# A change to a kernel

A Trainium2 kernel in raw Bass. Each change is traced through the code before it is run; then its result is given, and at the end why.

## The inputs

From the reference program:

~~~python
kernel_name = 'mk_pixart_seq_d2_seqx_r8_2d73e1'
~~~

The reference program's inputs, by name, type and shape:

~~~text
x: float32 [2, 512, 128]
cond_1024: float32 [2, 128]
ctx_1024: float32 [2, 77, 128]
L0_xcond_W_mod: float32 [128, 768]
L0_xcond_b_mod: float32 [768]
L0_xcond_W_qkv: float32 [128, 384]
L0_xcond_b_qkv: float32 [384]
L0_xcond_W_proj: float32 [128, 128]
L0_xcond_b_proj: float32 [128]
L0_xcond_W_qc: float32 [128, 128]
L0_xcond_b_qc: float32 [128]
L0_xcond_W_kvc: float32 [128, 256]
L0_xcond_b_kvc: float32 [256]
L0_xcond_W_cproj: float32 [128, 128]
L0_xcond_b_cproj: float32 [128]
L0_xcond_W_mlp1: float32 [128, 512]
L0_xcond_b_mlp1: float32 [512]
L0_xcond_W_mlp2: float32 [512, 128]
L0_xcond_b_mlp2: float32 [128]
L1_xcond_w_ada: float32 [128, 1152]
L1_xcond_b_ada: float32 [1152]
L1_xcond_w_qkv: float32 [128, 384]
L1_xcond_b_qkv: float32 [384]
L1_xcond_w_so: float32 [128, 128]
L1_xcond_b_so: float32 [128]
L1_xcond_w_q: float32 [128, 128]
L1_xcond_b_q: float32 [128]
L1_xcond_w_kv: float32 [128, 256]
L1_xcond_b_kv: float32 [256]
L1_xcond_w_co: float32 [128, 128]
L1_xcond_b_co: float32 [128]
L1_xcond_w_m1: float32 [128, 1024]
L1_xcond_b_m1: float32 [1024]
L1_xcond_w_m2: float32 [512, 128]
L1_xcond_b_m2: float32 [128]
~~~

## The kernel

This version passes the check below. Parts that the changes do not touch are left out, as marked.

~~~python
from contextlib import ExitStack
import numpy as np
import concourse.bass as bass
from concourse import mybir
ALU = mybir.AluOpType
ACT = mybir.ActivationFunctionType
F32 = mybir.dt.float32
BF16 = mybir.dt.bfloat16
AX_X = mybir.AxisListType.X
B, N, C, S = 2, 512, 128, 77
H, D = 16, 8
P = 128
NT = N // P
# ... lines 14 to 18 left out
G = 4
NG = H // G
HH = 8
HEADS = B * H
UNITS = B * NG * NT
LOOK = G + 3
STEPS = HEADS + LOOK + 2
T_OUT = UNITS // B + LOOK + 2
# ... lines 27 to 39 left out
SLOTS, DV = 16, D + 1
# ... lines 41 to 56 left out
OUTS = [("wproj", 1, 1, (0, 2)), ("wcproj", 1, 3, None), ("wmlp2", NC_, 4, (0, 5)),
        ("wso", 1, 6, (1, 2)), ("wco", 1, 8, (1, 5)), ("wm2", NC_, 9, (1, 8))]
GATES = [(0, 2), (0, 5), (1, 2), (1, 5), (1, 8)]
def rooms_in_turns():
# ... lines 61 to 74 left out
    use("X0", "rows", "q")
    use("X1", "rows", "k")
    use("M0", "qkv", 0, 0, "q")
    use("M1", "qkv", 0, 0, "k")
    for layer in range(2):
        if layer == 1:
            for b in range(B):
# ... lines 82 to 90 left out
                use("M1", "mT", 1, b)
        if layer == 0:
            for t in range(STEPS):
                j = t - LOOK - 1
                for q in range(NT):
                    if t < HEADS:
                        use("Y", "max", t, q)
                    if q < 2 and 0 <= t - LOOK < UNITS:
                        use("W", "sT", 0, t - LOOK, q)
                    if q == 1 and t % G == 0 and 1 <= t // G <= B * NG:
                        use("Y", "mT", 0, t // G - 1)
# ... lines 102 to 163 left out
def build(nc, ins, out):
    with ExitStack() as ctx:
        def sb(name, shape, dt=F32):
            return ctx.enter_context(nc.sbuf_tensor(name, shape, dt))
# ... lines 168 to 185 left out
        def filled(ins_, *key):
            ins_.then_inc(full[TURN[key][0]], 1)
        def read_room(eng, *key):
            r, t = TURN[key]
            eng.wait_ge(full[r], t + 1)
            return room(*key)
        def freed(ins_, *key):
            ins_.then_inc(free[TURN[key][0]], 1)
# ... lines 194 to 196 left out
        def wait_read(eng, *key):
            r, t = TURN[key]
            eng.wait_ge(free[r], t + 1)
# ... lines 200 to 212 left out
        for name, width in (("wqkv0", 3 * C), ("wproj", C), ("wqc0", C), ("wkv0", 2 * C),
                            ("wcproj", C), ("wmlp1", HID), ("wmlp2", NC_ * C),
                            ("wqkv1", 3 * C), ("wso", C), ("wqc1", C), ("wkv1", 2 * C),
                            ("wco", C), ("wm1", 2 * HID), ("wm2", NC_ * C)):
            W[name] = sb(name, [P, width])
        wqk = sb("wqk", [P, 2 * C])
        wrows = sb("wrows", [P, 2, NQ, QUAD])
        mneg0 = sb("mneg0", [G * NT, P])
        left = sb("left", [P, 2, HH * S])
        pr = sb("pr", [P, 2, HH * S])
        wqkF = left[:, :, :].rearrange("p k n -> p (k n)")[:, 0:2 * NQ * P]            .rearrange("p (n c j e) -> p n c j e", n=2, c=NQ, j=NQ)
        vecsF = pr[0:NV, 0, 0:NQ * P].rearrange("r (c j e) -> r c j e", c=NQ, j=NQ)
        colsF = sb("colsF", [P, NQ, NV])
        wide = sb("wide", [P, len(WIDE), C])
        gates = sb("gates", [P, len(GATES) * B, C])
        gw = {}
        gb = sb("gb", [P, len(OUTS), B, C])
        for o, (name, chunks, _, gate) in enumerate(OUTS):
            for b in range(B):
                gw[o, b] = sb(f"gw{o}", [P, chunks * C]) if gate and b else W[name]
# ... lines 233 to 239 stand in the diff
        silu2 = sb("silu2", [P, B])
        silu_c = sb("silu_c", [P, B])
        mod = [sb(f"mod{l}", [P, MODS[l], B]) for l in range(2)]
        stats = sb("stats", [P, B, NT, 6])
        mv = sb("mv", [P, B, NT, 2])
        vareps = sb("vareps", [P, B, NT])
        rstd = sb("rstd", [P, B, NT])
        cstats = sb("cstats", [S, B, 6])
        cmv = sb("cmv", [S, B, 2])
        cve = sb("cve", [S, B])
        crstd = sb("crstd", [S, B])
        chat = sb("chat", [S, B, C])
        ctxT = sb("ctxT", [P, 2, B * S])
        kcT = sb("kcT", [P, 2, B, S])
        kblk = sb("kblk", [P, B, H, S])
        vc = sb("vc", [S, 2, B, H, DV])
# ... lines 256 to 258 left out
        kf = xhat[:, :, :, :].rearrange("p b i c -> p b (i c)")
        res = sb("res", [P, B, 2, N])
        qp = sb("qp", [P, B, 3, N], BF16)
        kp = sb("kp", [P, B, 3, N], BF16)
        oraw = qp[:, :, :, :].rearrange("p b j t -> p (b j t)").bitcast(F32)[:, 0:2 * N]\
            .rearrange("p (k t) -> p k t", k=2)
        QS = [sb(f"QS{b}", [P, H, N], BF16) for b in range(B)]
        KS = [sb(f"KS{b}", [P, H, N], BF16) for b in range(B)]
        Q0, K0 = [QS[0][:, 2 * n:2 * n + 2, :].rearrange("p h t -> p (h t)").bitcast(F32) for n in range(2)]
        QF, KF = [KS[n][:, :, :].rearrange("p h t -> p (h t)").bitcast(F32)
                  .rearrange("p (b c t) -> p b c t", b=B, c=NQ) for n in range(2)]
        V = sb("V", [P, B, NT, H, DV])
        old = QS[1][:, :, :].rearrange("p h t -> p (h t)").bitcast(F32)
        VW = old[:, 0:B * NT * H * 2 * DV].rearrange("p (b i h w e) -> p b i h w e", b=B, i=NT, h=H, w=2)
        ow = [part.rearrange("p (i w c) -> p i w c", i=NT, w=2)
              for part in (old[0:WIN, 3 * N * 2:3 * N * 2 + 2 * N],
                           kp[:, :, :, :].rearrange("p b j t -> p (b j t)").bitcast(F32)[0:WIN, 0:2 * N])]
# ... lines 276 to 282 stand in the diff
        pcT = [big[0:S, :, :].rearrange("p k (h t) -> p k h t", h=H),
               QS[0][0:S, :, :].rearrange("p h t -> p (h t)").bitcast(F32).rearrange("p (k h t) -> p k h t", k=2, h=H)]
        gT = big[:, :, :].rearrange("p b (c t) -> p b c t", c=NC_)
        rden = sb("rden", [P, 2, SLOTS])
        rdenw = sb("rdenw", [WIN, 2, H, 2])
        o = res[:, :, 0, :].rearrange("p b (i c) -> p b i c", c=C)
        oT = res[:, :, 1, :]
        cmax = sb("cmax", [P, 2, HH])
        sc = gates[:, :, :].rearrange("p (k n) c -> p k (n c)", k=2)[:, :, 0:HH * S]
        top = sb("top", [P, 2, HH, 16])
        diff = early1[:, :].rearrange("p (k n) -> p k n", k=2)
        taken = early0[:, :].rearrange("p (k n) -> p k n", k=2)
        sa = [[qf[:, b, :], kf[:, b, :]] for b in range(B)]
        scr_q = nc.dram_tensor("scr_q", [B, 3 * D, H * N], BF16, kind="Internal").ap()
        scr_k = nc.dram_tensor("scr_k", [B, 5, D, H * N], BF16, kind="Internal").ap()
        s_x = each("x_loaded")
        s_vecs = sem("vecs_loaded")
# ... lines 300 to 331 left out
        s_stack = [each(f"stack_loaded{b}_", NG) for b in range(B)]
        s_ms = sem("max_split_steps")
        s_mrow = [sem("max_rows_loaded_a"), sem("max_rows_loaded_b")]
# ... lines 335 to 354 left out
        groups = [(b, g) for b in range(B) for g in range(NG)]
# ... lines 356 to 361 left out
        def load_w(eng, name, key):
            src = ins[key]
            dst = W[name][:, :]
            if src.shape[0] != P:
                src = src.rearrange("(c p) n -> p c n", p=P)
                dst = dst.rearrange("p (c n) -> p c n", n=C)
            eng.dma_start(dst, src).then_inc(s_w[name], 16)
# ... lines 369 to 373 left out
        def load_wide(eng, *rows):
            for n in rows:
                name, r = WIDE[n]
                src = ins[name[:2] + "_xcond" + name[2:]].rearrange("(r c) -> r c", c=C)[r:r + 1, :]
                eng.dma_start(wide[:, n, :], src.broadcast_to([P, C])).then_inc(s_wide, 16)
        def parts_to_scratch(sp, b):
            sp.wait_ge(s_parts[b], 2)
            sp.dma_start(scr_q[b].rearrange("(j d) (h t) -> (d h) j t", j=3, h=H),
                         qp[:, b, :, :]).then_inc(s_scr[b], 16)
            for first, n in ((0, 3), (3, 2)):
                sp.dma_start(scr_k[b, first:first + n].rearrange("i d (h t) -> (d h) i t", h=H),
                             kp[:, b, 0:n, :]).then_inc(s_scr[b], 16)
        def stacks(sp, b, *gs):
            sp.wait_ge(s_scr[b], 48)
            for g in gs:
                w = G * N
                rows = scr_q[b][:, g * w:(g + 1) * w]
                sp.dma_start(QS[b][0:ROWS, G * g:G * (g + 1), :].rearrange("r h t -> r (h t)"),
                             bass.AP(rows.tensor, rows.offset, [[H * N, 3 * D], [0, 3], [1, w]])
                             ).then_inc(s_stack[b][g], 16)
                rows = scr_k[b].rearrange("p d n -> (p d) n")[0:3 * D, g * w:(g + 1) * w]
                sp.dma_start(KS[b][0:ROWS, G * g:G * (g + 1), :].rearrange("r h t -> r (h t)"),
                             bass.AP(rows.tensor, rows.offset, [[H * N, 3 * D], [D * H * N, 3], [1, w]])
                             ).then_inc(s_stack[b][g], 16)
        def max_rows(sp, b, h0, nh, k, slot, sem_, done):
            sp.wait_ge(s_ms, done)
            n = nh * NT
            for j in range(3):
                sp.dma_start(QS[b][ROWS + j:ROWS + j + 1, h0:h0 + nh, :].rearrange("j h (i t) -> j (h i) t", t=P),
                             mparts[0:n, slot, j, :]).then_inc(sem_, 16)
        def window_max_rows(sp, b):
            wait_read(sp, "mT", 1, b)
            for j in range(NQ):
                sp.dma_start(QF[QUAD * j + D:QUAD * j + DV, b, :, :].rearrange("o c (i t) -> o (c i) t", t=P),
                             mneg[H * j:H * (j + 1), b, :]).then_inc(s_mwrow[b], 16)
        def pv_done(eng, k):
            n, kt = divmod(k, NT)
            if kt == NT - 1:
                wait_full(eng, "pv", 0, n)
            else:
                eng.wait_ge(s_pvd, n * (NT - 1) + kt + 1)
        def constant_rows(sp, b):
# ... lines 416 to 422 stand in the diff
            for j in range(G):
                sp.dma_start(Q0[QUAD * j + D:QUAD * j + DV, :].rearrange("o (i t) -> o i t", t=P),
                             mneg0[NT * j:NT * (j + 1), :]).then_inc(s_mrow0, 16)
        @block.sync
        def _(sp):
            load_x(sp, 0)
            load_w(sp, "wmod0", "L0_xcond_W_mod")
            load_w(sp, "wqkv0", "L0_xcond_W_qkv")
            load_x(sp, 1)
            sp.dma_start(ctxt[:, :, :], ins["ctx_1024"].rearrange("b s c -> s b c")).then_inc(s_ctx, 16)
            load_w(sp, "wkv0", "L0_xcond_W_kvc")
            load_w(sp, "wkv1", "L1_xcond_w_kv")
            load_w(sp, "wmod1", "L1_xcond_w_ada")
            parts_to_scratch(sp, 0)
            stacks(sp, 0, 1, 2, 3)
            constant_rows(sp, 0)
            load_w(sp, "wproj", "L0_xcond_W_proj")
            first_max_rows(sp)
            parts_to_scratch(sp, 1)
            for name, key in (("wqc0", "W_qc"), ("wcproj", "W_cproj"), ("wmlp1", "W_mlp1"), ("wmlp2", "W_mlp2")):
                load_w(sp, name, "L0_xcond_" + key)
            stacks(sp, 1, 0)
            constant_rows(sp, 1)
            for n, (b, g) in enumerate(groups):
                if n:
                    max_rows(sp, b, G * g, G, n, n % 2, s_mrow[n % 2], 3 * n)
                if 0 < n < NG:
                    stacks(sp, 1, n)
                if n == 1:
                    for name, key in (("wqkv1", "w_qkv"), ("wso", "w_so"), ("wqc1", "w_q"), ("wco", "w_co"),
                                      ("wm1", "w_m1"), ("wm2", "w_m2")):
                        load_w(sp, name, "L1_xcond_" + key)
            for b in range(B):
                window_max_rows(sp, b)
            for b in range(B):
                wait_read(sp, "out", 5, b)
                sp.dma_start(out[b, SHIFT:SHIFT + (NT - 1) * P, :].rearrange("(i p) c -> p i c", p=P),
                             x[:, b, 0:NT - 1, :]).then_inc(s_out, 16)
                sp.dma_start(out[b, SHIFT + (NT - 1) * P:N, :], x[0:P - SHIFT, b, NT - 1, :]).then_inc(s_out, 16)
                sp.dma_start(out[b, 0:SHIFT, :], x[P - SHIFT:P, b, NT - 1, :]).then_inc(s_out, 16)
            sp.wait_ge(s_out, 16 * 3 * B)
        @block.gpsimd
        def _(pool):
            pool.memset(ident[:, :], 0.0).then_inc(s_const, 1)
            pool.memset(mask16[:, :], 1.0).then_inc(s_const, 1)
            pool.wait_ge(s_const, 2)
            pool.affine_select(out=ident[:, :], in_=ident[:, :], compare_op=ALU.not_equal, fill=1.0, base=0,
                               pattern=[[-1, P]], channel_multiplier=1).then_inc(s_ident, 1)
            load_vecs(pool, s_vecs1, *(name for name in VECS if name[:2] == "L1"))
            pool.memset(wrows[:, :, :, D:QUAD], 0.0).then_inc(s_wrows, 1)
            pool.affine_select(out=mask16[:, :], in_=mask16[:, :], compare_op=ALU.is_ge, fill=0.0, base=0,
                               pattern=[[-D, H]], channel_multiplier=1).then_inc(s_const, 1)
            pool.wait_ge(s_const, 3)
            pool.affine_select(out=mask16[:, :], in_=mask16[:, :], compare_op=ALU.is_ge, fill=0.0, base=D - 1,
                               pattern=[[D, H]], channel_multiplier=-1).then_inc(s_const, 1)
            def more_consts():
                pool.memset(krow[:, :], 1.0).then_inc(s_const, 1)
                pool.memset(V[:, :, :, :, D:DV], 1.0).then_inc(s_ones, 1)
                pool.memset(vc[:, :, :, :, D:DV], 1.0).then_inc(s_ones, 1)
            def first_rows():
                pool.wait_ge(s_w["wqkv0"], 16)
                for n in range(2):
                    pool.tensor_copy(wrows[:, n, :, 0:D], W["wqkv0"][:, n * C:n * C + G * D]
# ... lines 486 to 489 left out
            def permute_qk():
                pool.wait_ge(s_w["wqkv0"], 16)
                for n in range(2):
                    pool.tensor_copy(wqk[:, n * C:(n + 1) * C].rearrange("p (d h) -> p d h", h=H),
                                     W["wqkv0"][:, n * C:(n + 1) * C].rearrange("p (h d) -> p d h", d=D))\
                        .then_inc(s_wqk, 1)
            def spread_qk():
                pool.wait_ge(s_w["wqkv1"], 16)
                for n in range(2):
                    pool.memset(wqkF[:, n, :, :, D:QUAD], 0.0).then_inc(s_wqk, 1)
                    pool.tensor_copy(wqkF[:, n, :, :, 0:D], W["wqkv1"][:, n * C:(n + 1) * C]
                                     .rearrange("p (c j d) -> p c j d", c=NQ, j=NQ)).then_inc(s_wqk, 1)
            def window_v_blanks():
                pool.wait_ge(s_blank, 3)
                pool.tensor_copy(VW.rearrange("p b i h w e -> p (b i h) (w e)"),
                                 blank[:, :].unsqueeze(1).broadcast_to([P, B * NT * H, 2 * DV])).then_inc(s_vwz, 1)
            def split_k(b):
                wait_read(pool, "qkv", 0, b, "k")
                pool.tensor_tensor(res[:, b, 1, :], kf[:, b, :], kp[:, b, 0, :], ALU.subtract).then_inc(s_kres[b], 1)
                pool.wait_ge(s_qhi[b], 1)
                pool.tensor_tensor(res[:, b, 0, :], qf[:, b, :], qp[:, b, 0, :], ALU.subtract).then_inc(s_qres[b], 1)
                pool.wait_ge(s_kmid[b], 1)
                pool.tensor_tensor(kp[:, b, 2, :], res[:, b, 1, :], kp[:, b, 1, :], ALU.subtract)\
                    .then_inc(s_parts[b], 1)
# ... lines 514 to 519 stand in the diff
                    for b in reversed(range(B)):
                        if gate:
                            gk = GATES.index(gate) * B + b
                            wait_read(pool, "gates", gk // 4)
                            if b == 0:
                                pool.wait_ge(s_gw[n], chunks + 1)
                            for c in range(chunks):
                                pool.tensor_tensor(gw[n, b][:, c * C:(c + 1) * C], W[name][:, c * C:(c + 1) * C],
                                                   gates[:, gk, :], ALU.mult).then_inc(s_gw[n], 1)
                            pool.wait_ge(s_wide, 16 * len(WIDE))
                            pool.tensor_tensor(gb[:, n, b, :], wide[:, row, :], gates[:, gk, :], ALU.mult)\
                                .then_inc(s_gw[n], 1)
                        else:
                            pool.wait_ge(s_wide, 16 * len(WIDE))
                            pool.tensor_copy(gb[:, n, b, :], wide[:, row, :]).then_inc(s_gw[n], 1)
            def gw_done(n):
                return B * (OUTS[n][1] * (1 if OUTS[n][3] else 0) + 1)
            def add_bias(n, b):
                pool.wait_ge(s_gw[n], gw_done(n))
                pool.wait_ge(s_hat[b], n + 1)
                pool.tensor_tensor(x[:, b, :, :], x[:, b, :, :],
                                   gb[:, n, b, :].unsqueeze(1).broadcast_to([P, NT, C]), ALU.add)\
                    .then_inc(s_xb[b], 1)
            def ctx_blocks(layer):
                pool.wait_ge(s_const, 4)
                wait_read(pool, "kc")
                if layer:
                    wait_read(pool, "out", 1, B - 1)
                for b in range(B):
                    pool.tensor_tensor(kblk[:, b, :, :], kcT[:, layer, b, :].unsqueeze(1).broadcast_to([P, H, S]),
                                       mask16[:, :].unsqueeze(2).broadcast_to([P, H, S]), ALU.mult)\
                        .then_inc(s_kblk, 1)
            pool.wait_ge(s_mh, 1)
            ln_rstd(0, 0)
            first_rows()
            permute_qk()
            ln_rstd(0, 1)
            more_consts()
            pool.wait_ge(s_cst, 2 * B + 1)
            pool.tensor_tensor(crstd[:, :], cve[:, :], minus_half[0:S, 0:B], ALU.pow).then_inc(s_crs, 1)
            for b in range(B):
                split_k(b)
            ctx_blocks(0)
            spread_qk()
# ... lines 564 to 573 stand in the diff
            for b in range(B):
                ln_rstd(3, b)
            for b in range(B):
                add_bias(3, b)
            ctx_blocks(1)
            ln_rstd(4, 0)
            add_bias(4, 0)
            for e in range(HALVES):
                k = e % 2
                wait_read(pool, "sc", 1, e)
                pool.wait_ge(s_top, 3 * HH * e + HH)
                if e >= 2:
                    pool.wait_ge(s_ex, HALVES + 2 * (e - 1))
                pool.tensor_tensor(diff[:, k, :].rearrange("p (h s) -> p h s", s=S),
                                   sc[:, k, :].rearrange("p (h s) -> p h s", s=S),
                                   top[:, k, :, 0:1].broadcast_to([P, HH, S]), ALU.subtract).then_inc(s_diff, 1)
                pool.wait_ge(s_ex, HALVES + 2 * (e + 1))
                pool.tensor_tensor(pr[:, k, :], pr[:, k, :], taken[:, k, :], ALU.mult).then_inc(s_pr, 1)
# ... lines 592 to 601 left out
        def _(act):
# ... lines 603 to 606 left out
            act.activation(half_tanh[:, :], cols0[:, 0:B], ACT.Tanh, scale=0.5).then_inc(s_ht, 1)
            load_wide(act, *range(len(WIDE)))
            def ln_out(n, b):
                ps = read_room(act, "lnT", n, b)
                if n == 1:
                    ins_ = act.activation(hT[:, b, :], ps, ACT.Copy)
                else:
# ... lines 614 to 617 left out
                    ins_ = act.activation(hT[:, b, :], ps, ACT.Identity, scale=mod[layer][:, shift + 1, b:b + 1],
                                          bias=mod[layer][:, shift, b:b + 1])
                freed(ins_, "lnT", n, b)
            def k_out(b):
                ps = read_room(act, "qkv", 0, b, "k")
                c = VECS["L0_b_qkv"] + 1
                act.activation(kf[:, b, :], ps, ACT.Identity, bias=cols_dh[:, c:c + 1])
                freed(act.activation(kp[:, b, 0, :], ps, ACT.Identity, bias=cols_dh[:, c:c + 1]), "qkv", 0, b, "k")
            def rows_k_out():
                ps = read_room(act, "rows", "k")
                r = VECS["L0_b_qkv"] + 1
                ins_ = act.activation(K0[:, :], ps, ACT.Identity, bias=colsF[:, 0, r:r + 1])
                freed(ins_, "rows", "k")
            def q_first(b):
                wait_read(act, "qkv", 0, b, "q")
                act.activation(qp[:, b, 0, :], qf[:, b, :], ACT.Copy).then_inc(s_qhi[b], 1)
            def k_mid(b):
                act.wait_ge(s_kres[b], 1)
                act.activation(kp[:, b, 1, :], res[:, b, 1, :], ACT.Copy).then_inc(s_kmid[b], 1)
            def q_mid(b):
                act.wait_ge(s_qres[b], 1)
                act.activation(qp[:, b, 1, :], res[:, b, 0, :], ACT.Copy).then_inc(s_qmid[b], 1)
            def window_k_out(b):
                r = VECS["L1_b_qkv"] + 1
                for c in range(NQ):
                    ps = read_room(act, "qkv", 1, b, "k", c)
                    freed(act.activation(KF[:, b, c, :], ps, ACT.Identity, bias=colsF[:, c, r:r + 1]),
                          "qkv", 1, b, "k", c)
            def gates_out(n):
                ps = read_room(act, "gates", n)
# ... lines 648 to 653 stand in the diff
                for half in range(2):
                    ps = read_room(act, "sT", 0, u, half)
                    freed(act.activation(pT[:, u % 2, 1024 * half:1024 * (half + 1)], ps, ACT.Exp),
                          "sT", 0, u, half)
            def exp_window(u):
                if u >= 2:
                    wait_full(act, "pv", 1, u - 2)
                for half in range(2):
                    ps = row_groups(read_room(act, "sT", 1, u, half))
                    freed(act.activation(pT[:, u % 2, N * half:N * (half + 1)].rearrange("p (j n) -> p j n", j=2),
                                         ps, ACT.Exp), "sT", 1, u, half)
            def pv_out(kind, layer, n):
                ps = read_room(act, kind, layer, n)
                if n >= 2:
                    wait_full(act, kind + "T", layer, n - 2)
                wide_ = HALF if (kind, layer) == ("pv", 1) else N
                freed(act.activation(oraw[:, n % 2, 0:wide_], ps[:, 0:wide_], ACT.Copy), kind, layer, n)
            def oT_out(m, b):
                ps = read_room(act, "oT", m, b)
                ins_ = act.activation(oT[:, b, :], ps, ACT.Copy)
                freed(ins_, "oT", m, b)
            for layer in range(2):
# ... lines 676 to 685 left out
                        q_first(b)
                        k_mid(b)
                        q_mid(b)
                if layer == 0:
                    ps = read_room(act, "ctxT")
                    freed(act.activation(ctxT[:, :, :], ps[:, 0:2 * B * S].rearrange("p (l n) -> p l n", l=2), ACT.Copy),
                          "ctxT")
                    gates_out(0)
                    ps = read_room(act, "kc")
                    for l2 in range(2):
                        c = VECS["L0_b_kvc" if l2 == 0 else "L1_b_kv"]
                        ins_ = act.activation(kcT[:, l2, :, :], ps[:, l2 * B * S:(l2 + 1) * B * S]
                                              .rearrange("p (b s) -> p b s", b=B), ACT.Identity, bias=cols[:, c:c + 1])
                    freed(ins_, "kc")
                    gates_out(1)
                    gates_out(2)
# ... lines 702 to 707 stand in the diff
                                    act.wait_ge(s_scr[b], 48)
                            pv_out("pv", 0, j // NT - 1)
                        if j == T_OUT - LOOK:
                            oT_out(0, 0)
                        if j == T_OUT + 5 - LOOK:
                            ln_out(1, 0)
                    pv_out("pv", 0, B * NG - 1)
                else:
                    for u in range(NT + 2):
                        exp_window(u)
                        if u:
                            pv_out("pv", 1, u - 1)
                    oT_out(2, 0)
                    exp_window(6)
                    pv_out("pv", 1, 5)
                    exp_window(7)
                    ln_out(4, 0)
                for e in range(HALVES + 4):
# ... lines 726 to 731 left out
                    if layer == 1 and e < HALVES:
                        ps = read_room(act, "sc", 1, e)
# ... lines 734 to 736 left out
                        freed(act.activation(sc[:, k, :].rearrange("p (a n) -> p a n", a=2),
                                             ps.rearrange("p (a n) -> p a n", a=2)[:, :, 0:HH * S // 2], ACT.Copy),
# ... lines 739 to 743 left out
                    if layer == 1 and 1 <= e <= HALVES:
# ... lines 745 to 752 left out
                        act.activation(taken[:, k, :], left[:, k, :], ACT.Exp, scale=-1.0, bias=negbig[:, 0:1])\
                            .then_inc(s_ex, 1)
                    f = e - 1 - layer
                    if 0 <= f < HALVES:
# ... lines 757 to 759 left out
                        for part in range(2):
                            ps = read_room(act, "pT", layer, f, part)
                            h0 = HH * (f % 2) + 4 * part
                            freed(act.activation(pcT[layer][:, s % 2, h0:h0 + 4, :],
                                                 ps[0:S, :].rearrange("p (h t) -> p h t", t=P), ACT.Copy),
# ... lines 765 to 773 left out
                        oT_out(2 * layer + 1, 0)
                    if e == 16:
                        ln_out(3 * layer + 2, 0)
                for b in range(B):
                    if b:
                        oT_out(2 * layer + 1, 1)
                        ln_out(3 * layer + 2, 1)
                    for c in range(NC_):
                        ps = read_room(act, "mlp", layer, b, c)
                        if layer == 0:
                            v = VECS["L0_b_mlp1"] + c
                            ins_ = act.activation(gT[:, b, c, :], ps, ACT.Gelu_apprx_tanh, bias=cols[:, v:v + 1])
                        else:
                            v = VECS["L1_b_m1"] + c
                            if c >= 2:
                                wait_read(act, "mlpb", b, c - 2)
                            ins_ = act.activation(sa[b][c % 2], ps, ACT.Silu, bias=cols[:, v:v + 1])
# ... lines 791 to 797 stand in the diff
                    dve.wait_ge(s_hat[b], n)
                else:
                    dve.wait_ge(s_x[b], 48)
                for i in range(NT):
                    last = dve.bn_stats(stats[:, b, i, :], x[:, b, i, :])
                last.then_inc(s_stat[b], 1)
                dve.wait_ge(s_stat[b], n + 1)
                for i in range(NT):
                    last = dve.bn_aggr(mv[:, b, i, :], stats[:, b, i, :])
                last.then_inc(s_mv[b], 1)
                dve.wait_ge(s_mv[b], n + 1)
                dve.tensor_scalar(vareps[:, b, :], mv[:, b, :, 1], EPS, None, ALU.add).then_inc(s_ve[b], 1)
            def ln_norm(n, b):
                dve.wait_ge(s_rstd[b], n + 1)
                for i in range(NT):
                    last = dve.tensor_scalar(xhat[:, b, i, :], x[:, b, i, :], mv[:, b, i, 0:1], rstd[:, b, i:i + 1],
                                             ALU.subtract, ALU.mult)
                last.then_inc(s_hat[b], 1)
            def q_out(b):
                c = VECS["L0_b_qkv"]
                ps = read_room(dve, "qkv", 0, b, "q")
                freed(dve.tensor_scalar(qf[:, b, :], ps, cols_dh[:, c:c + 1], SCALE, ALU.add, ALU.mult), "qkv", 0, b, "q")
            def window_q_out(b):
                r = VECS["L1_b_qkv"]
                for c in range(NQ):
                    ps = read_room(dve, "qkv", 1, b, "q", c)
                    freed(dve.tensor_scalar(QF[:, b, c, :], ps, colsF[:, c, r:r + 1], SCALE, ALU.add, ALU.mult),
                          "qkv", 1, b, "q", c)
            def window_v_out(b):
                ps = read_room(dve, "qkv", 1, b, "v")
                if b == 0:
                    dve.wait_ge(s_vwz, 1)
                for w in range(2):
                    own = slice(w * WIN, (w + 1) * WIN)
                    ins_ = dve.tensor_tensor(VW[own, b, :, :, w, 0:D],
                                             ps[own, :].rearrange("p (i h d) -> p i h d", i=NT, d=D),
                                             wide[own, BV[1], :].rearrange("p (h d) -> p h d", d=D).unsqueeze(1)
                                             .broadcast_to([WIN, NT, H, D]), ALU.add)
                freed(ins_, "qkv", 1, b, "v")
            def v_out(b):
                layer = 0
                ps = read_room(dve, "qkv", layer, b, "v")
                if b == 0:
                    dve.wait_ge(s_ones, 2)
                    dve.wait_ge(s_wide, 16 * len(WIDE))
                for i in range(NT):
                    ins_ = dve.tensor_tensor(V[:, b, i, :, 0:D],
# ... lines 845 to 867 stand in the diff
                r = rden[:, k % 2, :].rearrange("p (i h) -> p i h", i=ni)
                dve.reciprocal(r, ps[:, :, :, D]).then_inc(s_rden, 1)
                state["rden"] = k + 1
                dve.wait_ge(s_rden, k + 1)
                freed(dve.tensor_tensor(dst, ps[:, :, :, 0:D], r.unsqueeze(3).broadcast_to([P, ni, nh, D]), ALU.mult),
                      *key)
            def o_view(b, i0, ni, h0, nh):
                return o[:, b, i0:i0 + ni, D * h0:D * (h0 + nh)].rearrange("p i (h d) -> p i h d", d=D)
            def residual(n, b):
                ps = read_room(dve, "out", n, b)
                dve.wait_ge(s_xb[b], n + 1)
                ins_ = dve.tensor_tensor(x[:, b, :, :], ps.rearrange("p (i c) -> p i c", c=C), x[:, b, :, :], ALU.add)
                freed(ins_, "out", n, b)
            def mod_out(layer, part):
                ps = read_room(dve, "mods", layer, part)
                k0, k1 = MOD_PARTS[layer][part]
                bias = cols0[:, B + k0:B + k1] if layer == 0 else cols[:, VECS["L1_b_ada"]:VECS["L1_b_ada"] + 9]
                freed(dve.tensor_tensor(mod[layer][:, k0:k1, :], ps[:, 0:B * (k1 - k0)].rearrange("p (k b) -> p k b", b=B),
                                        bias.unsqueeze(2).broadcast_to([P, k1 - k0, B]), ALU.add),
# ... lines 887 to 907 left out
            ps = read_room(dve, "first")
            freed(dve.tensor_copy(cols0[:, :], ps[:, 0:NV0]), "first")
            wait_read(dve, "first")
            dve.wait_ge(s_ht, 1)
            dve.scalar_tensor_tensor(out=silu2[:, :], in0=half_tanh[:, :], scalar=1.0, in1=cols0[:, 0:B],
                                     op0=ALU.add, op1=ALU.mult).then_inc(s_sil, 1)
            dve.wait_ge(s_sil, 1)
            dve.tensor_scalar(silu_c[:, :], silu2[:, :], 0.5, None, ALU.mult).then_inc(s_sil, 1)
# ... lines 916 to 919 left out
            dve.tensor_copy(vecs_dh[:, :].rearrange("r (d h) -> r d h", h=H),
# ... lines 921 to 923 left out
            ps = read_room(dve, "vecs")
            dve.tensor_copy(cols[:, :], ps[:, 0:NV])
            dve.tensor_copy(cols_dh[:, :], ps[:, 64:64 + NV])
            freed(dve.tensor_copy(colsF[:, :, :], ps[:, 128:128 + 64 * NQ].rearrange("p (c r) -> p c r", c=NQ)[:, :, 0:NV]),
                  "vecs")
            ln_stats(0, 1)
            def rows_q_out():
                r = VECS["L0_b_qkv"]
                ps = read_room(dve, "rows", "q")
                freed(dve.tensor_scalar(Q0[:, :], ps, colsF[:, 0, r:r + 1], SCALE, ALU.add, ALU.mult), "rows", "q")
# ... lines 934 to 944 left out
            def ctx_norm():
                dve.wait_ge(s_crs, 1)
                for c in range(B):
                    dve.tensor_scalar(chat[:, c, :], ctxt[:, c, :], cmv[:, c, 0:1], crstd[:, c:c + 1],
                                      ALU.subtract, ALU.mult).then_inc(s_chat, 1)
            def vc_out():
                ps = read_room(dve, "vc")
                for l2 in range(2):
                    for b in range(B):
                        o0 = (l2 * B + b) * C
                        ins_ = dve.tensor_tensor(vc[:, l2, b, :, 0:D],
                                                 ps[0:S, o0:o0 + C].rearrange("p (h d) -> p h d", d=D),
                                                 wide[0:S, BVC[l2], :].rearrange("p (h d) -> p h d", d=D), ALU.add)
                freed(ins_, "vc")
            def qc_out(layer, b):
                c = VECS["L0_b_qc" if layer == 0 else "L1_b_q"]
                ps = read_room(dve, "qc", layer, b)
                freed(dve.tensor_scalar(qf[:, b, :], ps, cols[:, c:c + 1], SCALE, ALU.add, ALU.mult), "qc", layer, b)
            def reduce_windows(b):
                for i in range(NT):
                    for half in range(2):
                        ps = row_groups(read_room(dve, "maxw", b, i, half))
                        freed(dve.tensor_reduce(mxw[:, b, 2 * half:2 * half + 2, :, i],
                                                ps.rearrange("p j (c k) -> p j c k", k=WIN), AX_X, ALU.max),
                              "maxw", b, i, half)
                ps = read_room(dve, "mT", 1, b)
                freed(dve.tensor_scalar(mneg[:, b, :], ps[0:H * NT, 0:P], -1.0, None, ALU.mult), "mT", 1, b)
            def divide_window(u):
                b, i = steps[u]
                ps = read_room(dve, "pvT", 1, u)[0:WIN, :].rearrange("p (h q) -> p h q", q=QUAD)[:, :, 0:2 * DV]\
# ... lines 975 to 978 left out
                freed(dve.tensor_tensor(ow[b][:, i, :, :].rearrange("p w (h d) -> p h w d", d=D), ps[:, :, :, 0:D],
                                        r.unsqueeze(3).broadcast_to([WIN, H, 2, D]), ALU.mult), "pvT", 1, u)
            def gate_mul(b, c):
                v = VECS["L1_b_m1"] + NC_ + c
                ps = read_room(dve, "mlpb", b, c)
                wait_read(dve, "mlp", 1, b, c)
                freed(dve.scalar_tensor_tensor(out=gT[:, b, c, :], in0=ps[:, 0:N], scalar=cols[:, v:v + 1],
                                               in1=sa[b][c % 2], op0=ALU.add, op1=ALU.mult), "mlpb", b, c)
            for layer in range(2):
# ... lines 988 to 996 left out
                    window_v_out(1)
                    reduce_windows(1)
                else:
                    q_out(0)
                    ln_norm(0, 1)
                    for t in range(STEPS):
                        n, hh = divmod(t, G)
                        if t < HEADS and hh == 0 and n >= 3:
                            wait_full(dve, "mT", 0, n - 3)
                        for q in range(NT):
                            if t < HEADS:
                                ps = read_room(dve, "max", t, q)
                                at = NT * q + hh if n == 0 else NT * hh + q
                                freed(dve.tensor_reduce(mx[:, n % 3, at:at + 1], ps, AX_X, ALU.max), "max", t, q)
                            if q == 1 and hh == 0 and 1 <= n <= B * NG:
                                if n == 1:
# ... lines 1013 to 1020 stand in the diff
                            mod_out(0, 1)
                        if t == 2:
                            q_out(1)
                            ctx_norm()
                        if t == 3:
                            v_out(0)
                            mod_out(1, 0)
                        if t == 4:
                            v_out(1)
                        if t == 6:
                            vc_out()
                        j = t - LOOK - 1
                        if j > 0 and j % NT == 0:
                            b, g = groups[j // NT - 1]
                            divide(("pvT", 0, j // NT - 1), o_view(b, 0, NT, G * g, G), NT, G)
                        if t == T_OUT + 2:
# ... lines 1037 to 1051 left out
                for e in range(HALVES + 4):
                    k = e % 2
                    if layer == 0 and e < HALVES:
                        ps = read_room(dve, "sc", 0, e)
# ... lines 1056 to 1062 left out
                        freed(dve.tensor_tensor(
                            sc[:, k, :].rearrange("p (a h s) -> p a h s", a=2, s=S), pv3,
                            cmax[:, k, :].rearrange("p (a h) -> p a h", a=2).unsqueeze(3)
                            .broadcast_to([P, 2, HH // 2, S]), ALU.subtract), "sc", 0, e)
                    if layer == 1 and e < HALVES:
# ... lines 1068 to 1082 left out
                        for h in range(HH):
                            dve.wait_ge(s_top, base + 2 * HH + h + 1)
                            ins_ = dve.match_replace(out=row(left, h), in_to_replace=top[:, k, h, 8:16],
                                                     in_values=row(left, h), imm_value=-BIG)
                        ins_.then_inc(s_left, 1)
                    if e >= 5 and e % 2:
                        s = (e - 5) // 2
                        b, i = steps[s]
                        divide(("pvcT", layer, s), o_view(b, i, 1, 0, H), 1, H)
# ... lines 1092 to 1120 left out
        def _(pe):
# ... lines 1122 to 1206 left out
            def first_rows_qk():
                pe.wait_ge(s_wrows, 3)
                wait_read(pe, "lnT", 0, 0)
                for n, part in enumerate("qk"):
                    ps = open_room(pe, "rows", part)
                    filled(pe.matmul(ps, wrows[:, n, :, :].rearrange("p j e -> p (j e)"), hT[:, 0, :],
                                     start=True, stop=True), "rows", part)
            def gate_rows(n):
                ps = open_room(pe, "gates", n)
                for k in range(4 * n, min(4 * n + 4, len(GATES) * B)):
                    (gl, gi), b = GATES[k // B], k % B
                    pe.wait_ge(s_mod, gl + 2)
                    last = pe.matmul(ps[:, (k % 4) * C:(k % 4 + 1) * C],
                                     mod[gl][:, gi, b:b + 1].broadcast_to([P, P]), ident[:, :], start=True, stop=True)
# ... lines 1221 to 1249 left out
            def max_L0(j, q):
                b, h = divmod(j, H)
                if j < G:
                    if j == 0 and q == 0:
                        wait_read(pe, "rows", "q")
                        wait_read(pe, "rows", "k")
# ... lines 1256 to 1259 left out
                if q == 0 and h % G == 0:
                    pe.wait_ge(s_stack[b][h // G], 32)
# ... lines 1262 to 1264 left out
            def sT_L0(j, half):
                n, kt = divmod(j, NT)
                b, g = groups[n]
                if kt == 0 and half == 0:
                    if n == 0:
                        pe.wait_ge(s_mrow0, 16 * G)
                    else:
                        pe.wait_ge(s_konst[b], 16 * 3)
                        pe.wait_ge(s_mrow[n % 2], 48 * ((n + 1) // 2))
# ... lines 1274 to 1281 left out
                for t in range(2):
                    h = G * g + 2 * half + t
# ... lines 1284 to 1286 left out
            def pv_L0(j):
# ... lines 1288 to 1294 left out
                for hh in range(G):
                    last = pe.matmul(ps[QUAD * hh:QUAD * hh + DV, :], V[:, b, kt, G * g + hh, :],
# ... lines 1297 to 1310 left out
            def mx_turn(key, src, rows, *last_max):
                ps = open_room(pe, *key)
                wait_read(pe, *last_max)
                filled(pe.transpose(ps[0:rows, 0:P], src, ident[:, :]), *key)
# ... lines 1315 to 1334 left out
            def cross_pv(layer, s):
# ... lines 1336 to 1339 left out
                for h in range(H):
                    if h % 4 == 0:
                        wait_read(pe, "pT", layer, 2 * s + h // HH, h // 4 % 2)
                    q, c = h % G * QUAD, h // G
# ... lines 1344 to 1346 left out
            def window_maxima(b):
# ... lines 1348 to 1361 left out
                mx_turn(("mT", 1, b), mxw[:, b, :, :, :].rearrange("p j c i -> p (j c i)"), H * NT,
                        "maxw", b, NT - 1, 1)
            def window(item):
# ... lines 1365 to 1387 left out
                elif stage == "V":
# ... lines 1389 to 1393 left out
                    for h in range(H):
# ... lines 1395 to 1407 left out
            def mlp_in(layer, b, c):
                name = "wmlp1" if layer == 0 else "wm1"
# ... lines 1410 to 1419 left out
            for layer in range(2):
# ... lines 1421 to 1427 left out
                if layer == 0:
                    for t in range(STEPS):
                        j = t - LOOK - 1
                        for q in range(NT):
                            if t < HEADS:
                                max_L0(t, q)
                            if q < 2 and 0 <= t - LOOK < UNITS:
                                sT_L0(t - LOOK, q)
                            if q == 1 and t % G == 0 and 1 <= t // G <= B * NG:
                                n = t // G - 1
                                mx_turn(("mT", 0, n), mx[:, n % 3, :], G * NT, "max", t - 1, NT - 1)
# ... lines 1439 to 1460 left out
                        if t == T_OUT:
                            o_turn(0, 0, "pvT", 0, NG - 1)
# ... lines 1463 to 1471 left out
                for e in range(-1, HALVES + 3):
# ... lines 1473 to 1483 left out
                    if e == ARRIVE[layer]["oT"]:
                        o_turn(2 * layer, 1, "pvT", layer, B * (NG if layer == 0 else NT) - 1)
# ... lines 1486 to 1531 left out
~~~

## The check

Each version is built for the chip and then run in the instruction-level simulator with its race detector on. The run must end, and the outputs must be finite and agree with the reference within bounds. A version can fail by a data race, a semaphore race, a deadlock, NaN or inf, wrong values, a read of memory that it has not written, or a refusal by the build. The simulator fills memory that was never written with NaN and refuses most reads of bytes that still belong to an earlier tile.

## Change 1, to the kernel above

~~~diff
--- before.py
+++ after.py
@@ -233,7 +233,7 @@
         ident = sb("ident", [P, P])
         blank = sb("blank", [P, 2 * DV])
         mask16 = sb("mask16", [P, H])
-        krow = sb("krow", [1, 3 * P], BF16)
+        krow = sb("krow", [1, P], BF16)
         negbig = sb("negbig", [P, 1])
         minus_half = sb("minus_half", [P, NT])
         half_tanh = sb("half_tanh", [P, B])
@@ -276,7 +276,7 @@
         mneg = sb("mneg", [H * NT, B, P])
         mx = sb("mx", [P, 3, G * NT])
         mxw = sb("mxw", [P, B, NQ, NQ, NT])
-        mres = sb("mres", [G * NT, P])
+        mres = sb("mres", [G * NT, 2, P])
         mparts = sb("mparts", [G * NT, 2, 3, P], BF16)
         big = sb("big", [P, 2, NT * N])
         pT = big
@@ -416,7 +416,7 @@
             sp.wait_ge(s_const, 5)
             for r in range(3):
                 sp.dma_start(KS[b][ROWS + r:ROWS + r + 1, :, :].rearrange("r h (i t) -> r (h i) t", t=P),
-                             krow[:, r * P:(r + 1) * P].unsqueeze(1).broadcast_to([1, H * NT, P]))\
+                             krow[:, :].unsqueeze(1).broadcast_to([1, H * NT, P]))\
                     .then_inc(s_konst[b], 16)
         def first_max_rows(sp):
             wait_read(sp, "mT", 0, 0)
@@ -514,6 +514,18 @@
                 pool.wait_ge(s_qmid[b], 1)
                 pool.tensor_tensor(qp[:, b, 2, :], res[:, b, 0, :], qp[:, b, 1, :], ALU.subtract)\
                     .then_inc(s_parts[b], 1)
+            def max_rest(n):
+                wait_read(pool, "mT", 0, n)
+                if n >= 3:
+                    pool.wait_ge(s_mrow[n % 2], 48 * ((n - 1) // 2))
+                k = 3 * (n - 1)
+                pool.tensor_tensor(mres[:, n % 2, :], mres[:, n % 2, :], mparts[:, n % 2, 0, :], ALU.subtract)\
+                    .then_inc(s_ms, 1)
+                pool.wait_ge(s_ms, k + 1)
+                pool.tensor_copy(mparts[:, n % 2, 1, :], mres[:, n % 2, :]).then_inc(s_ms, 1)
+                pool.wait_ge(s_ms, k + 2)
+                pool.tensor_tensor(mparts[:, n % 2, 2, :], mres[:, n % 2, :], mparts[:, n % 2, 1, :],
+                                   ALU.subtract).then_inc(s_ms, 1)
             def gate_outputs():
                 for n, (name, chunks, row, gate) in enumerate(OUTS):
                     pool.wait_ge(s_w[name], 16)
@@ -564,10 +576,15 @@
             gate_outputs()
             for b in range(B):
                 add_bias(0, b)
+            for n in range(1, 6):
+                max_rest(n)
             for n in (1, 2):
                 for b in range(B):
                     ln_rstd(n, b)
                     add_bias(n, b)
+                    if n == 1 and b == 0:
+                        max_rest(6)
+                        max_rest(7)
                     if n == 1 and b == 0:
                         wait_full(pool, "pv", 0, B * NG - 1)
                         window_v_blanks()
@@ -648,6 +665,14 @@
                 k = min(4, len(GATES) * B - 4 * n)
                 freed(act.activation(gates[:, 4 * n:4 * n + k, :],
                                      ps[:, 0:k * C].rearrange("p (k c) -> p k c", c=C), ACT.Copy), "gates", n)
+            def max_first(n):
+                ps = read_room(act, "mT", 0, n)[0:G * NT, 0:P]
+                if n >= 3:
+                    act.wait_ge(s_ms, 3 * (n - 2))
+                act.activation(mres[:, n % 2, :], ps, ACT.Copy, scale=-1.0)
+                if n >= 3:
+                    act.wait_ge(s_mrow[n % 2], 48 * ((n - 1) // 2))
+                freed(act.activation(mparts[:, n % 2, 0, :], ps, ACT.Copy, scale=-1.0), "mT", 0, n)
             def exp_sT(u):
                 if u >= 2:
                     pv_done(act, u - 2)
@@ -702,6 +727,8 @@
                 if layer == 0:
                     for j in range(UNITS):
                         exp_sT(j)
+                        if j % G == 1 and 2 <= (j + LOOK) // G <= B * NG:
+                            max_first((j + LOOK) // G - 1)
                         if j and j % NT == 0:
                             if j == NT:
                                 for b in range(B):
@@ -791,7 +818,7 @@
                         freed(ins_, "mlp", layer, b, c)
         @block.vector
         def _(dve):
-            state = {"rden": 0, "ms": 0}
+            state = {"rden": 0}
             def ln_stats(n, b):
                 if n:
                     wait_read(dve, "out", n - 1, b)
@@ -845,23 +872,6 @@
                                              ps[:, i * C:(i + 1) * C].rearrange("p (h d) -> p h d", h=H),
                                              wide[:, BV[layer], :].rearrange("p (h d) -> p h d", d=D), ALU.add)
                 freed(ins_, "qkv", layer, b, "v")
-            def split_max(n, rows, key):
-                k = state["ms"]
-                slot = n % 2
-                ps = read_room(dve, *key)[0:rows, 0:P]
-                if n >= 3:
-                    dve.wait_ge(s_mrow[slot], 48 * ((n - 1) // 2))
-                dve.tensor_scalar(mparts[0:rows, slot, 0, :], ps, -1.0, None, ALU.mult).then_inc(s_ms, 1)
-                dve.wait_ge(s_ms, k + 1)
-                ins_ = dve.scalar_tensor_tensor(out=mres[0:rows, :], in0=ps, scalar=-1.0,
-                                                in1=mparts[0:rows, slot, 0, :], op0=ALU.mult, op1=ALU.subtract)
-                freed(ins_, *key)
-                wait_read(dve, *key)
-                dve.tensor_copy(mparts[0:rows, slot, 1, :], mres[0:rows, :]).then_inc(s_ms, 1)
-                dve.wait_ge(s_ms, k + 2)
-                dve.tensor_tensor(mparts[0:rows, slot, 2, :], mres[0:rows, :], mparts[0:rows, slot, 1, :],
-                                  ALU.subtract).then_inc(s_ms, 1)
-                state["ms"] = k + 3
             def divide(key, dst, ni, nh):
                 ps = read_room(dve, *key).rearrange("p (i h e) -> p i h e", i=ni, e=QUAD)
                 k = state["rden"]
@@ -1013,8 +1023,6 @@
                                     ps = read_room(dve, "mT", 0, 0)
                                     freed(dve.tensor_scalar(mneg0[:, :], ps[0:G * NT, 0:P], -1.0, None, ALU.mult),
                                           "mT", 0, 0)
-                                else:
-                                    split_max(n - 1, G * NT, ("mT", 0, n - 1))
                         if t == 0:
                             ctx_stats()
                         if t == 1:
~~~

### Trace

1. The hunks in the diff's order.
   - `krow` shrinks from [1, 384] to [1, 128] bf16.
   - `mres` grows from [16, 128] to [16, 2, 128] fp32.
   - `constant_rows` sends all of `krow` for each r.
   - gpsimd gains `max_rest(n)`, which uses `mT` room, `s_mrow`, `s_ms`, `mres` and `mparts`.
   - gpsimd calls it for n = 1..5 after `gate_outputs()` and the two `add_bias(0, b)`, and for n = 6, 7 after `add_bias(1, 0)`.
   - The scalar engine gains `max_first(n)`, called inside the `exp_sT` loop.
   - The vector engine loses `state["ms"]`, `split_max` and its call.

2. `krow`: the writer is `pool.memset(krow[:, :], 1.0)`, which covers whatever width it has. The new source `krow[:, :].unsqueeze(1).broadcast_to([1, H * NT, P])` is [1, 64, 128]. The destination row is 16*512 = 8192 elements viewed as [1, 64, 128], so the shapes match. All three rows were ones before and still are. Nothing is lost here.

3. Space: `mres` adds 512 bytes per partition and `krow` gives back 512 bytes. The sum does not move.

4. Which n does the scalar loop cover? G = 4, NG = 4, LOOK = 7, UNITS = 2*4*4 = 32. The test is `j % G == 1 and 2 <= (j + LOOK) // G <= B * NG`. At j = 1, 8 // 4 = 2 gives `max_first(1)`. At j = 13, 20 // 4 = 5 gives `max_first(4)`. At j = 25, 32 // 4 = 8 gives `max_first(7)`. At j = 29, 36 // 4 = 9 is refused. So n = 1..7 occur once each, and n = 0 stays on the vector engine with `mneg0`.

5. Buffer reuse: could `max_first(3)` overwrite slot 1 of `mres` while n = 1 still reads it? It waits `s_ms` >= 3*(3-2) = 3, and `max_rest(1)` raises `s_ms` to 3 with its last read. For `mparts` it waits `s_mrow[1]` >= 48*(2//2) = 48, which is all three DMAs of n = 1. For n = 7 the values are 15 and 48*3 = 144, covering n = 1, 3, 5. The slots are guarded.

6. The handoff to gpsimd: the first activation (`mres`) carries no increment. The second frees the room, and gpsimd does `wait_read(pool, "mT", 0, n)`. The Trainium skill's PSUM page calls the ScalarE queue strict FIFO. `k_out` relies on the same shape: `kf` is written without an increment just before the counted write. GpSimd touches only SBUF in `max_rest`, so it is not asked to read PSUM; the two PSUM reads are on ScalarE, which may read it.

7. `s_ms` counts: with k = 3*(n-1), gpsimd raises it to k+1, k+2, k+3 and waits in between. The only incrementer is now gpsimd, and `max_rows` waits `done` = 3*n. The values agree: n = 1 needs 3, n = 7 needs 21.

8. Can each `s_ms` increment be reached in time? The sync engine's stream, `for n, (b, g) in enumerate(groups)`: at n = 0 nothing is issued (`if n` is false, `0 < n < NG` is false, `n == 1` is false). At n = 1 the first act is `max_rows(sp, b, G * g, G, n, ...)`, which opens with `sp.wait_ge(s_ms, done)`, done = 3. Only afterwards, still at n = 1, come `stacks(sp, 1, 1)` and then `load_w` for `wqkv1`, `wso`, `wqc1`, `wco`, `wm1`, `wm2`. These loads therefore stand behind `s_ms` >= 3 in the sync engine's program.

9. The gpsimd stream before the first `max_rest`: `split_k` for both batches, `ctx_blocks(0)`, `spread_qk()`, then `gate_outputs()`, two `add_bias(0, b)`, and `for n in range(1, 6): max_rest(n)`. `spread_qk` begins `pool.wait_ge(s_w["wqkv1"], 16)`. `load_w` is what raises `s_w[name]`, by 16, and the printed load of `wqkv1` is the one in step 8. So gpsimd stops in `spread_qk` until the sync engine passes `s_ms` >= 3.

10. Does anything else raise `s_ms` to 3? In the old code the vector engine's `split_max(1, ...)` did so at t = 8, independently of gpsimd. That call and its body are removed. The new increments are all in `max_rest`, and `max_rest(1)` comes after `spread_qk()` on the same in-order instruction stream. `s_ms` is 0 at this point and stays 0.

11. Could an unseen line load `wqkv1` earlier? The sync block is printed whole, and it holds the load. Scalar-engine lines 603 to 606 are left out, but a second load of the same weight would make this one redundant. Even with `wqkv1` aside, `gate_outputs` waits `s_w["wso"]` at its third entry, then `s_w["wco"]` and `s_w["wm2"]`. All three are loaded at the same n = 1 place and all precede `max_rest(1)`. One cycle would remain.

12. The rest of the stall: PE at `sT_L0(4, 0)` waits `s_mrow[1]` >= 48, which needs `max_rows` for n = 1, so it stops at step t = 11. ScalarE stops once no further `sT` room is filled. It has already run `max_first(1)` at j = 1, which does not help, since gpsimd has not reached its reader. No engine left running can break the ring.

13. Weighing: shapes, slots, semaphore totals and numerics of the split hold. The placement does not: the sync engine waits for `s_ms` = 3 before issuing `wqkv1` and `wso`, while gpsimd waits for `wqkv1` (and `wso`) before raising `s_ms`. This holds on every schedule, since both are program order on one engine each, and no racing access was found ahead of it. The forecast is a deadlock.

Verdict before the run: it deadlocks (chance of passing: 3 in 100).

### Result

The version deadlocked.

~~~text
DeadlockException: Deadlock detected!
simulate(): machine quiescent with 14 timeline(s) still parked — deadlock:
  Core 0: SP waits for PL, PL waits for SP.
  Core 0: SP is stuck at I-101 (DMACopy, kernel.py:402): max_split_steps (Sem188) is 0 and must be >= 3. PL I-295 (TensorTensor, kernel.py:522) would add 1, but comes 53 instructions after I-217, where PL is stuck; 20 more instructions would add to it.
  Core 0: PL is stuck at I-217 (Memset, kernel.py:499): loaded_wqkv1 (Sem130) is 0 and must be >= 16. SP I-107 (DMACopy, kernel.py:368) would add
~~~

## Trying a fix

Steps 8 and 9 found it. SP at I-101 is `max_rows` for n = 1, where `max_split_steps` is 0 of 3; PL at I-217 is `spread_qk`, where `loaded_wqkv1` is 0 of 16. All six loads must precede that wait, which also mends step 11's waits.

~~~diff
--- before.py
+++ after.py
@@ -449,5 +449,5 @@
                 if 0 < n < NG:
                     stacks(sp, 1, n)
-                if n == 1:
+                if n == 0:
                     for name, key in (("wqkv1", "w_qkv"), ("wso", "w_so"), ("wqc1", "w_q"), ("wco", "w_co"),
                                       ("wm1", "w_m1"), ("wm2", "w_m2")):
~~~

At n = 0 the loop has no wait, so all six loads are issued before `s_ms` is awaited. `spread_qk` and `gate_outputs` then proceed, and `max_rest(1)` needs `mT` turn 1, filled at t = 8, before PE's wait at t = 11. Later turns keep that order. Counts and space stay the same. The loads have separate printed tensors; an ordering in left-out lines that relied on the late load is the remaining risk. Chance of passing: 85 in 100.

The patched version passed the check.

The run confirms that the one-line move ends the deadlock and that no second fault shows in the simulator; the patched version was not run on a chip. It cures the fault, adds no wait and keeps the whole change. "All six loads must precede that wait" is too wide: gpsimd waits for `wqkv1`, `wso`, `wco` and `wm2` before `max_rest(1)`, not for `wqc1` or `wm1`. The n = 1 row DMAs are now issued behind six loads.

## Why change 1 failed

The rule comes from the code: each engine runs its waits in program order, so a load issued after a wait cannot feed an instruction that must run before that wait can be satisfied. The same sync and `spread_qk` lines stand in the passing kernel. There `split_max` on the vector engine raised `s_ms`, outside gpsimd's stream. A chip would hang too (not run): the Trainium skill's page on debugging hangs lists unsatisfiable semaphore waits as a cause.

The trace in hindsight. Steps 8 to 10 decided it, and the message and the passing run bear them out.

Step 11 is false in "at its third entry": `OUTS` runs `wproj`, `wcproj`, `wmlp2`, `wso`, so `wso` is the fourth. Its conclusion survives, since `wso`, `wco` and `wm2` are all awaited before `max_rest(1)`.

Step 11's doubt about an unseen load is settled: the message names SP I-107 for `loaded_wqkv1`, which reads 0. Step 10's "independently of gpsimd" is too wide: `split_max(1, ...)` needed gpsimd's earlier `split_k(0)`, through `s_parts` and the stacks, though nothing from `spread_qk()` on.

Step 12's stopping points for PE and ScalarE are not in the printed message, which counts 14 parked timelines and says where only SP and PL are stuck. The patched version passed, so the ring hid no second fault that the check finds.

To carry over. When the instructions that raise a semaphore move to another engine, list every wait ahead of them in that engine's stream, and check that nothing needed there is issued, directly or through another engine, behind a wait that the moved instructions must satisfy.
